# A change to a kernel

A Trainium2 kernel in raw Bass. Each change is traced through the code before it is run; then its result is given, and at the end why.

## The inputs

The reference program's inputs, by name, type and shape:

~~~text
x: float32 [8, 128, 128]
ctx_2048: float32 [8, 128, 256]
itok_Bx1_68_817: int32 [8, 1]
L0_attn_ln_gamma: float32 [128]
L0_attn_ln_beta: float32 [128]
L0_attn_Wq: float32 [128, 1024]
L0_attn_Wk: float32 [128, 1024]
L0_attn_Wv: float32 [128, 1024]
L0_attn_Wo: float32 [1024, 128]
L0_xattn_b: float32 [128]
L0_ffn_router_w: float32 [8, 128]
L0_ffn_gate_w: float32 [8, 256, 128]
L0_ffn_up_w: float32 [8, 256, 128]
L0_ffn_down_w: float32 [8, 128, 256]
~~~

## The kernel

This version passes the check below. Parts that the changes do not touch are left out, as marked.

~~~python
from contextlib import ExitStack
import concourse.bass as bass
from concourse import mybir
F32 = mybir.dt.float32
F32R = mybir.dt.float32r
BF16 = mybir.dt.bfloat16
F16 = mybir.dt.float16
I32 = mybir.dt.int32
ALU = mybir.AluOpType
ACT = mybir.ActivationFunctionType
AX_X = mybir.AxisListType.X
SIZE = {F32: 4, F32R: 4, BF16: 2, F16: 2, I32: 4}
P = 128
B = 8
D = 128
H = 16
DH = 64
HU = 4
UB = H // HU
NU = B * UB
GB = 2
NG = B // GB
TG = H // 2
NT = NG * TG
XH = D // H
PARTS = 3
KROWS = PARTS * PARTS * XH
KMAX = KROWS + 2 * PARTS
KALL = KMAX + PARTS
VC = PARTS * XH + 1
EPS = 1e-5
E = 8
FI = 256
NTOK = B * P
NF = NG * E
PT_LAG, PV_LAG = 2, 3
TAIL = UB - 1 + PV_LAG
XLEAD = 2 * UB
XS = NU - XLEAD
ST_LAG = XLEAD
PX_LAG = ST_LAG + 2
XTAIL = UB - 1 + PX_LAG
X2T = XTAIL + 4
ROUTE = XTAIL + 6
SX_ALT = XLEAD + 2 * (TAIL - UB + 1)
EL_DVE = 16
W0 = NU - UB
F0 = NU + UB * 2
STEPS = F0 + NF + 3
assert UB * (GB - 1) + X2T + 1 < XLEAD + 2 * (F0 - NU)
def x_items(n):
    if n < XS:
        return ()
    return (n - XS,) if n < NU else (XLEAD + 2 * (n - NU), XLEAD + 2 * (n - NU) + 1)
def mask_parts():
    import numpy as np
    rest, out = np.float32(-1e12), []
    for _ in range(PARTS):
        top = np.array([rest], np.float32).view(np.uint32) & np.uint32(0xFFFF0000)
        out.append(float(top.view(np.float32)[0]))
        rest = np.float32(rest - np.float32(out[-1]))
    assert rest == 0
    return out
def decoder_layer(nc, x_in, ctx_in, seq_len, gamma, beta, wq, wk, wv, wo, key_bias, router_w, gate_w, up_w,
                  down_w, out):
    stack = ExitStack()
    with stack:
        sem = lambda name: stack.enter_context(nc.semaphore(name))
        KB = 1024
        base = (nc.sbuf_base + 63) // 64 * 64
        ARENA = 207 * KB
        stack.enter_context(nc.sbuf_tensor("arena", [P, ARENA // 4 + 16], F32))
        def at(name, kb, shape, dt=F32):
            n = SIZE[dt]
            for size in shape[1:]:
                n *= size
            assert kb * KB + n <= ARENA, name
            return nc.alloc_sbuf_tensor_at(name, shape, dt, offset=base + int(kb * KB))
        def shelf(kb, end):
            cur = [kb * KB]
            def put(name, shape, dt=F32):
                n = SIZE[dt]
                for size in shape[1:]:
                    n *= size
                t = nc.alloc_sbuf_tensor_at(name, shape, dt, offset=base + cur[0])
                cur[0] += (n + 31) // 32 * 32
                assert cur[0] <= end * KB, name
                return t
            return put
        X = at("X", 0, [P, B, D])
# ... lines 91 to 94 left out
        CV = at("CV", 16, [P, B, D])
        QP = at("QP", 20, [P, H, NTOK], BF16)
        KP = at("KP", 52, [P, H, NTOK], BF16)
# ... lines 98 to 103 left out
        VP = at("VP", 180, [P, 3, HU * D])
        EX = at("EX", 186, [P, 3, HU * P])
        PTs = at("PTs", 192, [P, 3, HU * P])
        WK = at("WK", 132, [P, H * DH])
        WQ = at("WQ", 136, [P, H * DH])
        WV = at("WV", 140, [P, H * DH])
        WKT = at("WKT", 144, [P, 8, D])
        WVT = at("WVT", 164, [P, 8, D])
        WQBD = at("WQBD", 168, [P, 8, 2, D])
        WOBD = at("WOBD", 186, [P, 8, 2, D])
        XHAT = at("XHAT", 20, [P, B, D])
        XTF = at("XTF", 24, [D, NTOK])
        put = shelf(52, 84)
        CK = put("CK", [P, B, D])
        CKT = put("CKT", [P, B, D])
        KR = put("KR", [D, P])
        KT = put("KT", [D, 2, PARTS, P], BF16)
        BROW = put("BROW", [1, P])
        BRES = put("BRES", [1, P])
        BPT = put("BPT", [1, PARTS, P], BF16)
        SLI = put("SLI", [B, 1], I32)
        SLF = put("SLF", [B, 1])
        KIX = put("KIX", [B, P])
        MPT = put("MPT", [B, PARTS, P], BF16)
        put = shelf(116, 132)
        XV = put("XV", [P, B, H, VC], BF16)
        E32 = put("E32", [P, 2, HU * P])
        PXS = put("PXS", [P, 2, H, VC])
        NMX2 = put("NMX2", [P, 2, H])
        MXT = put("MXT", [H, 2, PARTS, P], BF16)
        MR = put("MR", [H, P])
        WTE = put("WTE", [P, GB, E])
        EH = at("EH", 172, [P, 4, HU * P], F16)
        EL = at("EL", 176, [P, 4, HU * P], F16)
        WH = [at("WGh", 148, [D, E, FI], F32R), at("WUh", 132, [D, E, FI], F32R)]
        WL = [at("WGl", 156, [D, E, FI], F32R), at("WUl", 140, [D, E, FI], F32R)]
        WD = at("WD", 164, [P, E, 2, D])
        GRAW = at("GRAW", 84, [P, 2 * E, D])
        URAW = at("URAW", 92, [P, 2 * E, D])
        DRAW = at("DRAW", 100, [P, E, 2, P])
        X2Th = at("X2Th", 84, [D, NG, GB * P], F32R)
        X2Tl = at("X2Tl", 88, [D, NG, GB * P], F32R)
        SG = at("SG", 92, [P, 2, 2, GB * P])
        HT = at("HT", 96, [P, 2, 2, GB * P])
        Z = at("Z", 100, [P, B, D])
        OUT = at("OUT", 104, [P, B, D])
        put = shelf(108, 116)
        LG, PR, EQ, HOT1, HOT2, WT = (put(n, [P, NG, GB, E]) for n in ("LG", "PR", "EQ", "HOT1", "HOT2", "WT"))
        ROWS = put("ROWS", [P, 8, GB])
        NUM = put("NUM", [P, D])
        XR = put("XR", [P, H])
        put = shelf(198, 207)
        ID = put("ID", [P, P])
        ONES = put("ONES", [P, P], BF16)
        Y = put("Y", [P, 2, D])
        QT = put("QT", [P, 2, PARTS, P], BF16)
        QR = put("QR", [D, P])
        QTN = put("QTN", [P, D])
        GBC = put("GBC", [P, 2])
        HALF = put("HALF", [P, B])
        NMX = put("NMX", [P, 4, HU])
        SUM = put("SUM", [P, 4, HU])
        RCP = put("RCP", [P, 4, HU])
        BST = put("BST", [P, B, 6])
        BMV = put("BMV", [P, B, 2])
        VE = put("VE", [P, B])
        RS = put("RS", [P, B])
        TST = put("TST", [P, 6])
        TMV = put("TMV", [P, 2, 2])
        TVE = put("TVE", [P, 2])
        TRS = put("TRS", [P, 2])
        RW = put("RW", [D, E])
        RWh = put("RWh", [D, E], F32R)
        RWl = put("RWl", [D, E], F32R)
        bank = [stack.enter_context(nc.psum_tensor(f"bank{i}", [P, 512], F32)) for i in range(8)]
        T_BANK, V_BANK, S_BANK, PT_BANK, ACC = 0, 1, (2, 3), 4, 6
        G_BANK, U_BANK, ST_BANK, PX_BANK, SX_BANK, Y_BANK = 0, 1, (2, 3), 4, 5, 6
        sx_bank = lambda x: bank[Y_BANK] if SX_ALT <= x < SX_ALT + 12 and x % 2 else bank[SX_BANK]
        TURNED = bank[7][:, 0:P]
        MX_T = bank[7][0:H, P:2 * P]
        ROUTER = bank[7][:, 2 * P:2 * P + GB * E]
        dram = lambda name, shape, dt: nc.dram_tensor(name, shape, dt, kind="Internal").ap()
        k_rows = dram("k_rows", [PARTS, PARTS, XH * H, NTOK], BF16)
        q_rows = dram("q_rows", [B, PARTS, PARTS, XH * H, P], BF16)
        m_rows = dram("m_rows", [B, PARTS * H, P], BF16)
# ... lines 189 to 203 left out
        m_out = [sem(f"m_out{b}") for b in range(B)]
        m_in = [sem(f"m_in{b}") for b in range(B)]
# ... lines 206 to 210 left out
        def due(n, first, every, count):
            i, off = divmod(n - first, every)
            return i if off == 0 and 0 <= i < count else None
        k_step = lambda b: 2 * b + 3
        q_step = lambda b: UB * b + TAIL + 2
        by_dve = lambda m: m < EL_DVE and m % 2 == 1
        def el_done(m):
            mine = by_dve(m)
            return s["el_dve" if mine else "el_pool"], sum(by_dve(i) == mine for i in range(m + 1))
        @block.sync
        def _(sp):
# ... lines 222 to 235 left out
            def keys_out(b):
                sp.wait_ge(s["kt_done"], b + 1)
                for i in range(PARTS):
                    sp.dma_start(k_rows[i].rearrange("j r k -> r j k")[:, :, b * P:(b + 1) * P],
                                 KT[:, b % 2, :, :]).then_inc(k_out[b % 2], 16)
            def queries(b):
                sp.wait_ge(s["qt_done"], b + 1)
                for j in range(PARTS):
                    sp.dma_start(q_rows[b].rearrange("i j r q -> j r i q")[j], QT[:, b % 2, :, :]).then_inc(q_out[b], 16)
                sp.wait_ge(q_out[b], 16 * PARTS)
                sp.dma_start(QP[0:KROWS, :, b * P:(b + 1) * P],
                             q_rows[b].rearrange("i j (d h) q -> (i j d) h q", h=H)).then_inc(q_in[b], 16)
            def keys_in():
                for i in range(2):
                    sp.wait_ge(k_out[i], 16 * PARTS * B // 2)
                sp.wait_ge(s["rows_out"], 32)
                sp.dma_start(KP[0:KROWS, :, :],
                             k_rows.rearrange("i j (d h) k -> (i j d) h k", h=H)).then_inc(s["kp_in"], 16)
                sp.dma_start(KP[KROWS:KROWS + PARTS, :, :].rearrange("r h (b k) -> r (h b) k", k=P),
                             bias_rows[:, None, :].broadcast_to([PARTS, H * B, P])).then_inc(s["kp_in"], 16)
                for b in range(B):
                    sp.dma_start(KP[KROWS + PARTS:KMAX, :, b * P:(b + 1) * P],
                                 mask_rows[b, :, None, :].broadcast_to([PARTS, H, P])).then_inc(s["kp_in"], 16)
                sp.dma_start(KP[KMAX:KALL, :, :].rearrange("r h (b k) -> r (h b) k", k=P),
                             ONES[0:PARTS, None, :].broadcast_to([PARTS, H * B, P])).then_inc(s["kp_in"], 16)
            sp.wait_ge(s["ones_ready"], 1)
            sp.wait_ge(s["xtl_done"], 2)
            sp.dma_start(QP[KROWS:KMAX, :, :].rearrange("r h (b q) -> r (h b) q", q=P),
                         ONES[0:KMAX - KROWS, None, :].broadcast_to([KMAX - KROWS, H * B, P])).then_inc(s["one_rows"], 16)
            for n in range(STEPS):
                if (b := due(n, k_step(0), 2, B)) is not None:
                    keys_out(b)
                    if b == B - 1:
                        keys_in()
                if (b := due(n, q_step(0), UB, B)) is not None:
                    queries(b)
                if n == TG * (NG - 1):
                    sp.wait_ge(s["t_full"], NT)
                    sp.dma_start(GRAW[:, :, :], gate_w.rearrange("e (c p) h -> p (e c) h", p=P)).then_inc(s["gate_in"], 16)
                    sp.dma_start(URAW[:, :, :], up_w.rearrange("e (c p) h -> p (e c) h", p=P)).then_inc(s["up_in"], 16)
                if n == NU + 2:
                    sp.wait_ge(s["v_full"], NU)
                    sp.dma_start(DRAW[:, :, :, :], down_w.rearrange("e h (c i) -> h e c i", c=2)).then_inc(s["down_in"], 16)
                for x in x_items(n):
                    if (b := due(x, UB, UB, B)) is not None:
                        sp.wait_ge(s["mt_done"], b + 1)
                        sp.dma_start(m_rows[b].rearrange("(p h) q -> h p q", h=H), MXT[:, b % 2, :, :]).then_inc(m_out[b], 16)
                        sp.wait_ge(m_out[b], 16)
                        sp.dma_start(QP[KMAX:KALL, :, b * P:(b + 1) * P],
                                     m_rows[b].rearrange("(p h) q -> p h q", h=H)).then_inc(m_in[b], 16)
                if (grp := due(n, F0 + E + 1, E, NG)) is not None:
                    for b in range(GB * grp, GB * grp + GB):
                        sp.wait_ge(s["out_ready"], b + 1)
                        sp.dma_start(out[b], OUT[:, b, :]).then_inc(s["stored"], 16)
            sp.wait_ge(s["stored"], 16 * B)
        @block.gpsimd
        def _(pool):
            g = nc.gpsimd
            chain = [0]
            def link(ins):
                chain[0] += 1
                ins.then_inc(s["pool_link"], 1)
                pool.wait_ge(s["pool_link"], chain[0])
# ... lines 299 to 319 left out
            def deviation(i):
                pool.wait_ge(s["var_ready"], i + 1)
                g.tensor_tensor(TRS[:, i % 2:i % 2 + 1], TVE[:, i % 2:i % 2 + 1], HALF[:, 0:1],
                                ALU.pow).then_inc(s["rstd_ready"], 1)
            for n in range(STEPS):
                if (b := due(n, TAIL, UB, B)) is not None:
                    deviation(b)
                if n < NU:
                    pool.wait_ge(s["sum_recip"], n + 1)
                    e = EX[:, n % 3, :].rearrange("q (h k) -> q h k", h=HU)
# ... lines 330 to 334 left out
                if n == XS:
                    pool.wait_ge(s["s_full"], TG * (NG - 1))
                    g.memset(XV[:, :, :, VC - 1:VC].rearrange("k b h c -> k (b h) c"), 1.0)
                    g.iota(WTE[:, :, :], pattern=[[0, GB], [-1, E]], base=E, channel_multiplier=0,
                           allow_small_or_imprecise_dtypes=True).then_inc(s["consts"], 1)
                for x in x_items(n):
                    if (b := due(x, UB, UB, B)) is not None:
                        pool.wait_ge(s["mxr_done"], b + 1)
                        link(g.tensor_copy(MXT[:, b % 2, 1, :], MR[:, :]))
                        g.tensor_tensor(MXT[:, b % 2, 2, :], MR[:, :], MXT[:, b % 2, 1, :], ALU.subtract).then_inc(s["mt_done"], 1)
                    m = x - ST_LAG
                    if 0 <= m < NU and not by_dve(m):
# ... lines 347 to 351 left out
                    if (b := due(x, XTAIL, UB, B)) is not None:
# ... lines 353 to 358 left out
                        link(g.tensor_tensor(num, num, part(0), ALU.add))
                    if (b := due(x, XTAIL + 1, UB, B)) is not None:
                        num = NUM[:, :].rearrange("q (h d) -> q h d", h=H)
                        pool.wait_ge(s["num_done"], b + 1)
# ... lines 363 to 366 left out
                        g.tensor_tensor(Y[:, b % 2, :], NUM[:, :], X1[:, b, :], ALU.add).then_inc(s["sums_added"], 1)
                    if (b := due(x, XTAIL + 2, UB, B)) is not None:
                        deviation(B + b)
                if (grp := due(n, F0 + E + 1, E, NG)) is not None:
                    pool.wait_ge(s["last_var"], grp + 1)
                    gb = slice(GB * grp, GB * grp + GB)
                    g.tensor_tensor(RS[:, gb], VE[:, gb], HALF[:, gb], ALU.pow).then_inc(s["last_rstd"], 1)
        @block.scalar
        def _(act):
# ... lines 376 to 380 left out
            def setup(i, out_ap, then):
                act.wait_ge(s["setup_full"], i + 1)
                a.activation(out_ap, sbank(i)[:, :], ACT.Copy).then_inc(then, 1)
            def t_high(t):
                grp, pair = divmod(t, TG)
                act.wait_ge(s["t_full"], t + 1)
                b_ = bank[t % 2] if t < TG else bank[T_BANK]
                a.activation(Th[:, grp % 2, :, 2 * pair:2 * pair + 2, :].rearrange("d b h k -> d h b k"),
                             b_[:, :].rearrange("d (h b k) -> d h b k", h=2, b=GB), ACT.Copy).then_inc(s["th_done"], 1)
            for i in range(2):
                setup(K0 + i, WKT[:, 4 * i:4 * i + 4, :], set_done[K0 + i])
            for i in range(2):
                act.wait_ge(s["xtf_done"], i + 1)
                a.activation(XTh[:, 512 * i:512 * i + 512], XTF[:, 512 * i:512 * i + 512], ACT.Copy).then_inc(s["xth_done"], 1)
            for i in range(4):
                setup(M0 + i, Mh[:, 4 * i:4 * i + 4, :], s["mh_done"])
            for i in range(2):
                setup(WV0 + i, WVT[:, 4 * i:4 * i + 4, :], set_done[WV0 + i])
            for i in range(4):
                t_high(2 * i)
                t_high(2 * i + 1)
                setup(O0 + i, Vh[:, 4 * i:4 * i + 4, :], s["oh_done"])
            values = lambda p: XV[:, :, :, p * XH:(p + 1) * XH].rearrange("k b h d -> k (b h) d")
            raw_values = CV[:, :, :].rearrange("k b (h d) -> k (b h) d", h=H)
            for n in range(STEPS):
                if n in (XS + 1, XS + 3):
                    part = (n - XS) // 2
                    if part:
                        act.wait_ge(s["v0_left"], 1)
                    else:
                        act.wait_ge(s["cv_in"], 16)
                        act.wait_ge(s["s_full"], TG * (NG - 1))
                    a.activation(values(part), raw_values, ACT.Copy).then_inc(s["value_part"], 1)
                if n + TG < NT:
                    t_high(n + TG)
                if n < NU:
                    act.wait_ge(s["max_done"], n + 1)
                    if n >= 3:
                        act.wait_ge(s["pt_full"], n - 2)
                    for j in range(HU):
                        ins = a.activation(EX[:, n % 3, j * P:(j + 1) * P], bank[S_BANK[n % 2]][:, j * P:(j + 1) * P],
                                           ACT.Exp, bias=NMX[:, n % 4, j:j + 1], accum_out=SUM[:, n % 4, j:j + 1])
                    ins.then_inc(s["exp_done"], 1)
                k = n - PT_LAG
                if 0 <= k < NU:
                    act.wait_ge(s["v_full"], k + 1)
                    if k >= 3:
                        act.wait_ge(s["pv_full"], k - 2)
                    a.activation(VP[:, k % 3, :], bank[V_BANK][:, :], ACT.Copy).then_inc(s["v_done"], 1)
                if (b := due(n, k_step(0), 2, B)) is not None:
                    act.wait_ge(s["kt_full"], b + 1)
                    if b >= 2:
                        act.wait_ge(k_out[b % 2], 16 * PARTS * (b // 2))
                    a.activation(KT[:, b % 2, 0, :], TURNED, ACT.Copy).then_inc(s["kh_done"], 1)
                if (b := due(n, q_step(0), UB, B)) is not None:
                    act.wait_ge(s["qt_full"], b + 1)
                    if b >= 2:
                        act.wait_ge(q_out[b - 2], 16 * PARTS)
                    a.activation(QT[:, b % 2, 0, :], TURNED, ACT.Copy, scale=float(XH) ** -0.5).then_inc(s["qh_done"], 1)
                f = n - F0
                if 0 <= f < NF:
                    act.wait_ge(s["g_full"], f + 1)
                    if f >= 2:
                        act.wait_ge(s["hu_done"], f - 1)
                    a.activation(SG[:, f % 2, :, :].rearrange("i c t -> i (c t)"), bank[G_BANK][:, :],
                                 ACT.Tanh, scale=0.5).then_inc(s["tanh_done"], 1)
                for x in x_items(n):
                    if (b := due(x, UB, UB, B)) is not None:
                        act.wait_ge(s["mt_full"], b + 1)
                        if b >= 2:
                            act.wait_ge(m_out[b - 2], 16)
                        a.activation(MXT[:, b % 2, 0, :], MX_T, ACT.Copy).then_inc(s["mxh_done"], 1)
                    if (b := due(x, XTAIL, UB, B)) is not None:
                        act.wait_ge(s["px_full"], UB * b + UB)
                        if b >= 2:
                            act.wait_ge(s["sums_added"], b - 1)
                            act.wait_ge(s["num_done"], b - 1)
                        a.activation(PXS[:, b % 2, :, :].rearrange("q h c -> q (h c)"), bank[PX_BANK][:, 0:H * VC],
                                     ACT.Copy).then_inc(s["px_read"], 1)
                    m = x - ST_LAG
                    if 0 <= m < NU:
                        act.wait_ge(s["st_full"], m + 1)
                        if m >= 4:
# ... lines 464 to 466 left out
                        if m == 0:
                            act.wait_ge(s["s_full"], NU)
                        a.activation(EH[:, m % 4, :], bank[ST_BANK[m % 2]][:, :], ACT.Exp).then_inc(s["eh_done"], 1)
                        a.activation(E32[:, m % 2, :], bank[ST_BANK[m % 2]][:, :], ACT.Exp).then_inc(s["e32_done"], 1)
                    if (b := due(x, X2T, UB, B)) is not None:
                        act.wait_ge(s["x2t_full"], b + 1)
                        grp, half = divmod(b, GB)
                        if b == 0:
                            act.wait_ge(s["w_full"], UB)
                        a.activation(X2Th[:, grp, half * P:(half + 1) * P], TURNED, ACT.Copy).then_inc(s["x2h_done"], 1)
                    if (grp := due(x, UB * (GB - 1) + ROUTE, UB * GB, NG)) is not None:
                        act.wait_ge(s["router_read"], grp + 1)
                        a.activation(PR[:, grp, :, :], LG[:, grp, :, :], ACT.Exp).then_inc(s["route_exp"], 1)
                    if x == x_items(n)[0] and (w := due(n, W0, 1, 3 * UB)) is not None:
                        act.wait_ge(s["w_full"], w + 1)
                        es = slice(2 * (w % 4), 2 * (w % 4) + 2)
                        if w < 8:
                            a.activation(WH[w // 4][:, es, :], bank[T_BANK][:, :].rearrange("h (e i) -> h e i", e=2),
                                         ACT.Copy).then_inc(s["wh_done"], 1)
                        else:
                            a.activation(WD[:, es, :, :], bank[T_BANK][:, :].rearrange("i (e c h) -> i e c h", e=2, c=2),
                                         ACT.Copy, scale=0.5).then_inc(s["w_done"], 1)
        @block.vector
        def _(dve):
            v = nc.vector
            chain = [0]
            def mark(ins):
                chain[0] += 1
                ins.then_inc(s["dve_link"], 1)
            def link(ins):
                mark(ins)
                dve.wait_ge(s["dve_link"], chain[0])
# ... lines 499 to 528 left out
            def low_weights(i, item, high, low_):
                hs = slice(4 * i, 4 * i + 4)
                v.tensor_tensor(low_[:, hs, :], sbank(item)[:, :].rearrange("p (h d) -> p h d", h=4),
                                high[:, hs, :].bitcast(F32), ALU.subtract).then_inc(set_done[item], 1)
            def t_low(t):
                grp, pair = divmod(t, TG)
                dve.wait_ge(s["th_done"], t + 1)
                b_ = bank[t % 2] if t < TG else bank[T_BANK]
                to = lambda T: T[:, grp % 2, :, 2 * pair:2 * pair + 2, :].rearrange("d b h k -> d h b k")
                v.tensor_tensor(to(Tl), b_[:, :].rearrange("d (h b k) -> d h b k", h=2, b=GB), to(Th).bitcast(F32),
                                ALU.subtract).then_inc(s["tl_done"], 1)
# ... lines 540 to 554 left out
            def statistics(i, y):
                link(v.bn_stats(TST[:, :], y))
                link(v.bn_aggr(TMV[:, i % 2, :], TST[:, :]))
                v.tensor_scalar(TVE[:, i % 2:i % 2 + 1], TMV[:, i % 2, 1:2], EPS, None, ALU.add).then_inc(s["var_ready"], 1)
            def normalise(i, to, y):
                dve.wait_ge(s["rstd_ready"], i + 1)
                return v.tensor_scalar(to, y, TMV[:, i % 2, 0:1], TRS[:, i % 2:i % 2 + 1], ALU.subtract, ALU.mult)
            def route(grp, part):
                q = grp
                row = lambda i: ROWS[:, i, :]
                wide = lambda i: ROWS[:, i, :, None].broadcast_to([P, GB, E])
                pr, eq, lg = PR[:, q, :, :], EQ[:, q, :, :], LG[:, q, :, :]
                hots = HOT1[:, q, :, :], HOT2[:, q, :, :]
                dve.wait_ge(s["dve_link"], chain[0])
                if part == 0:
                    dve.wait_ge(s["router_full"], GB * (grp + 1))
                    router = ROUTER.rearrange("t (b e) -> t b e", b=GB)
                    link(v.tensor_reduce(row(0), router, axis=AX_X, op=ALU.max))
                    v.tensor_tensor(lg, router, wide(0), ALU.subtract).then_inc(s["router_read"], 1)
                elif part == 1:
                    dve.wait_ge(s["route_exp"], grp + 1)
                    link(v.tensor_reduce(row(1), pr, axis=AX_X, op=ALU.add))
                    link(v.reciprocal(row(2), row(1)))
                    mark(v.tensor_tensor(pr, pr, wide(2), ALU.mult))
                elif part in (2, 3):
                    k = part - 2
                    src = lg if k else pr
                    dve.wait_ge(s["consts"], 1)
                    link(v.tensor_reduce(row(3 + k), src, axis=AX_X, op=ALU.max))
                    link(v.tensor_tensor(eq, src, wide(3 + k), ALU.is_equal))
                    link(v.tensor_tensor(eq, eq, WTE[:, :, :], ALU.mult))
                    link(v.tensor_reduce(row(5), eq, axis=AX_X, op=ALU.max))
                    if k == 0:
                        link(v.tensor_tensor(hots[0], eq, wide(5), ALU.is_equal))
                        mark(v.scalar_tensor_tensor(lg, hots[0], -2.0, pr, ALU.mult, ALU.add))
                    else:
                        mark(v.tensor_tensor(hots[1], eq, wide(5), ALU.is_equal))
                else:
                    mark(v.tensor_tensor(row(6), row(3), row(4), ALU.add))
                    link(v.tensor_tensor(eq, hots[0], hots[1], ALU.add))
                    mark(v.reciprocal(row(7), row(6)))
                    link(v.tensor_tensor(eq, eq, pr, ALU.mult))
                    v.tensor_tensor(WT[:, q, :, :], eq, wide(7), ALU.mult).then_inc(s["weights_ready"], 1)
            def scores_max(x):
                b, u = unit(x)
                if u == 0 and b >= 2:
                    dve.wait_ge(s["mt_full"], b - 1)
                dve.wait_ge(s["sx_full"], x + 1)
                v.tensor_reduce(NMX2[:, b % 2, HU * u:HU * u + HU],
                                sx_bank(x)[:, :].rearrange("q (h k) -> q h k", h=HU),
                                axis=AX_X, op=ALU.max, negate=True).then_inc(s["maxx_done"], 1)
            def x_item(x):
                m = x - ST_LAG - 1
                if 0 <= m < NU and by_dve(m):
                    dve.wait_ge(s["e32_done"], m + 1)
                    if m >= 4:
                        dve.wait_ge(s["px_full"], m - 3)
                    v.tensor_tensor(EL[:, m % 4, :], E32[:, m % 2, :], EH[:, m % 4, :],
                                    ALU.subtract).then_inc(s["el_dve"], 1)
                if 0 <= x < NU:
                    scores_max(x)
                if (b := due(x, UB, UB, B)) is not None:
                    dve.wait_ge(s["mxh_done"], b + 1)
                    if b:
                        dve.wait_ge(s["mt_done"], b)
                    v.tensor_tensor(MR[:, :], MX_T, MXT[:, b % 2, 0, :], ALU.subtract).then_inc(s["mxr_done"], 1)
                if (b := due(x, XTAIL + 1, UB, B)) is not None:
                    dve.wait_ge(s["px_read"], b + 1)
                    if b:
                        dve.wait_ge(s["sums_added"], b)
                    v.reciprocal(XR[:, :], PXS[:, b % 2, :, VC - 1]).then_inc(s["num_done"], 1)
                if (b := due(x, XTAIL + 2, UB, B)) is not None:
                    dve.wait_ge(s["sums_added"], b + 1)
                    statistics(B + b, Y[:, b % 2, :])
                if (b := due(x, XTAIL + 3, UB, B)) is not None:
                    normalise(B + b, X2[:, b, :], Y[:, b % 2, :]).then_inc(s["x2_normed"], 1)
                if (b := due(x, X2T + 1, UB, B)) is not None:
                    grp, half = divmod(b, GB)
                    dve.wait_ge(s["x2h_done"], b + 1)
                    c = slice(half * P, (half + 1) * P)
                    v.tensor_tensor(X2Tl[:, grp, c], TURNED, X2Th[:, grp, c].bitcast(F32),
                                    ALU.subtract).then_inc(s["x2l_done"], 1)
                for part in range(5):
                    if (grp := due(x, UB * (GB - 1) + ROUTE + part, UB * GB, NG)) is not None:
                        route(grp, part)
            for n in range(STEPS):
                if n < NU:
                    dve.wait_ge(s["s_full"], n + 1)
                    v.tensor_reduce(NMX[:, n % 4, :], bank[S_BANK[n % 2]][:, :].rearrange("q (h k) -> q h k", h=HU),
                                    axis=AX_X, op=ALU.max, negate=True).then_inc(s["max_done"], 1)
                if n + TG < NT:
                    t_low(n + TG)
                k = n - PT_LAG
                if 0 <= k < NU:
                    dve.wait_ge(s["pt_full"], k + 1)
                    if k >= 3:
                        dve.wait_ge(s["pv_full"], k - 2)
                    v.tensor_copy(PTs[:, k % 3, :], bank[PT_BANK][:, :]).then_inc(s["pt_done"], 1)
                if (b := due(n, TAIL + 1, UB, B)) is not None:
                    normalise(b, X1[:, b, :], Y[:, b % 2, :])
# ... lines 655 to 658 left out
                if (b := due(n, TAIL, UB, B)) is not None:
# ... lines 660 to 662 left out
                    statistics(b, Y[:, b % 2, :])
                if (b := due(n, q_step(0), UB, B)) is not None:
                    dve.wait_ge(s["qh_done"], b + 1)
                    v.scalar_tensor_tensor(QR[:, :], TURNED, float(XH) ** -0.5, QT[:, b % 2, 0, :], ALU.mult,
                                           ALU.subtract).then_inc(s["q_read"], 1)
                    dve.wait_ge(s["q_read"], b + 1)
                    link(v.tensor_copy(QT[:, b % 2, 1, :], QR[:, :]))
                    v.tensor_tensor(QT[:, b % 2, 2, :], QR[:, :], QT[:, b % 2, 1, :], ALU.subtract).then_inc(s["qt_done"], 1)
                if (b := due(n, k_step(0), 2, B)) is not None:
# ... lines 672 to 674 left out
                    v.tensor_tensor(KR[:, :], TURNED, KT[:, b % 2, 0, :], ALU.subtract).then_inc(s["kr_done"], 1)
                if n in (XS + 1, XS + 3):
                    part = (n - XS) // 2
                    dve.wait_ge(s["value_part"], part + 1)
                    values = lambda p: XV[:, :, :, p * XH:(p + 1) * XH].rearrange("k b h d -> k (b h) d")
                    raw_values = CV[:, :, :].rearrange("k b (h d) -> k (b h) d", h=H)
                    v.tensor_tensor(values(2) if part else raw_values, raw_values, values(part),
                                    ALU.subtract).then_inc(s["vparts_ready" if part else "v0_left"], 1)
                if n < NU:
                    dve.wait_ge(s["exp_done"], n + 1)
                    v.reciprocal(RCP[:, n % 4, :], SUM[:, n % 4, :]).then_inc(s["sum_recip"], 1)
                items = x_items(n)
                f = n - F0
                if 0 <= f < NF:
                    dve.wait_ge(s["tanh_done"], f + 1)
                    gated = SG[:, f % 2, :, :].rearrange("i c t -> i (c t)")
                    v.scalar_tensor_tensor(gated, gated, 1.0, bank[G_BANK][:, :], ALU.add, ALU.mult).then_inc(s["gated"], 1)
                if items:
                    x_item(items[0])
                if (w := due(n, W0, 1, 2 * UB)) is not None:
                    dve.wait_ge(s["wh_done"], w + 1)
                    es = slice(2 * (w % 4), 2 * (w % 4) + 2)
                    v.tensor_tensor(WL[w // 4][:, es, :], bank[T_BANK][:, :].rearrange("h (e i) -> h e i", e=2),
                                    WH[w // 4][:, es, :].bitcast(F32), ALU.subtract).then_inc(s["w_done"], 1)
                if 0 <= f < NF:
                    dve.wait_ge(s["gated"], f + 1)
                    dve.wait_ge(s["u_full"], f + 1)
                    if f >= 2:
                        dve.wait_ge(s["dn_full"], f - 1)
                    v.tensor_tensor(HT[:, f % 2, :, :].rearrange("i c t -> i (c t)"), bank[U_BANK][:, :], gated,
                                    ALU.mult).then_inc(s["hu_done"], 1)
                if items[1:]:
                    x_item(items[1])
                f = n - F0 - 1
                if 0 <= f < NF:
# ... lines 710 to 720 left out
                    ins.then_inc(s["y_acc"], 1)
                if (grp := due(n, F0 + E, E, NG)) is not None:
                    dve.wait_ge(s["y_acc"], E * (grp + 1))
                    bs = range(GB * grp, GB * grp + GB)
# ... lines 725 to 730 left out
                    v.tensor_scalar(VE[:, bs[0]:bs[0] + GB], BMV[:, bs[0]:bs[0] + GB, 1], EPS, None,
                                    ALU.add).then_inc(s["last_var"], 1)
                if (grp := due(n, F0 + E + 1, E, NG)) is not None:
                    dve.wait_ge(s["last_rstd"], grp + 1)
                    for b in range(GB * grp, GB * grp + GB):
# ... lines 736 to 738 left out
        def _(pe):
            mm = nc.tensor.matmul
            turn = nc.tensor.transpose
            def split_mm(out_ap, ah, al, bh, bl):
                mm(out_ap, ah, bh, start=True, stop=False)
                mm(out_ap, ah, bl, start=False, stop=False)
                return mm(out_ap, al, bh, start=False, stop=True)
            pe.wait_ge(s["ident"], 1)
            def room(i):
                if i >= 4:
                    j = i - 4
                    if X0 <= j < X0 + 2:
                        pe.wait_ge(s["xtf_done"], j - X0 + 1)
                    else:
                        pe.wait_ge(set_done[j], 1)
            def transposes(i, src):
                room(i)
                for j in range(4):
                    ins = turn(sbank(i)[:, j * P:(j + 1) * P], src(j), ID[:, :])
                ins.then_inc(s["setup_full"], 1)
            def weight_product(i0, i, wt, bd):
                room(i0 + i)
                for j in range(2):
                    c = 2 * i + j
                    ins = mm(sbank(i0 + i)[:, 2 * D * j:2 * D * (j + 1)], wt[:, c, :],
                             bd[:, c, :, :].rearrange("p j d -> p (j d)"), start=True, stop=True)
                ins.then_inc(s["setup_full"], 1)
            def t_product(t):
                grp, pair = divmod(t, TG)
                pe.wait_ge(s["xtl_done"], grp // 2 + 1)
                if t < TG:
                    b_ = bank[t % 2]
                    pe.wait_ge(set_done[M0 + pair // 2], 1)
                    if t >= 2:
                        pe.wait_ge(s["tl_done"], t - 1)
                else:
                    b_ = bank[T_BANK]
                    pe.wait_ge(s["tl_done"], t)
                c = slice(grp * GB * P, (grp + 1) * GB * P)
                for j in range(2):
                    h = 2 * pair + j
                    ins = split_mm(b_[:, GB * P * j:GB * P * (j + 1)], Mh[:, h, :], Ml[:, h, :], XTh[:, c], XTl[:, c])
                ins.then_inc(s["t_full"], 1)
            def x_item(n, x):
                if (b := due(x, UB, UB, B)) is not None:
                    pe.wait_ge(s["maxx_done"], UB * (b + 1))
                    if b:
                        pe.wait_ge(s["mxr_done"], b)
                    pe.wait_ge(s["q_read"], sum(q_step(i) <= n for i in range(B)))
                    x2_before = sum(UB * i + X2T < x for i in range(B))
                    if x2_before:
                        pe.wait_ge(s["x2l_done"], x2_before)
                        if x2_before // GB:
                            pe.wait_ge(s["router_read"], x2_before // GB)
                    turn(MX_T, NMX2[:, b % 2, :], ID[:, :]).then_inc(s["mt_full"], 1)
                if 0 <= x < NU:
                    b, u = unit(x)
                    c = slice(b * P, (b + 1) * P)
                    if x == 0:
                        pe.wait_ge(s["kp_in"], 16 * (3 + B))
                        pe.wait_ge(s["one_rows"], 16)
                        pe.wait_ge(set_done[15], 1)
                    elif SX_ALT < x <= SX_ALT + 12:
# ... lines 802 to 807 left out
                    for j in range(HU):
                        h = HU * u + j
                        ins = mm(sx_bank(x)[:, j * P:(j + 1) * P], QP[0:KMAX, h, c], KP[0:KMAX, h, c], start=True, stop=True)
                    ins.then_inc(s["sx_full"], 1)
                m = x - ST_LAG
                if 0 <= m < NU:
                    b, u = unit(m)
                    c = slice(b * P, (b + 1) * P)
                    if m < 2:
                        pe.wait_ge(s["exp_done"], NU - 1 + m)
                    else:
                        pe.wait_ge(s["e32_done"], m - 1)
                    pe.wait_ge(m_in[b], 16)
                    for j in range(HU):
                        h = HU * u + j
                        ins = mm(bank[ST_BANK[m % 2]][:, j * P:(j + 1) * P], KP[0:KALL, h, c], QP[0:KALL, h, c], start=True, stop=True)
                    ins.then_inc(s["st_full"], 1)
                m = x - PX_LAG
                if 0 <= m < NU:
                    b, u = unit(m)
                    pe.wait_ge(*el_done(m))
                    if u == 0:
# ... lines 830 to 834 left out
                        else:
                            pe.wait_ge(s["pt_done"], NU)
                    for j in range(HU):
                        h = HU * u + j
# ... lines 839 to 841 left out
                    ins.then_inc(s["px_full"], 1)
                if (b := due(x, X2T, UB, B)) is not None:
                    pe.wait_ge(s["x2_normed"], b + 1)
                    pe.wait_ge(s["mxr_done"], sum(UB * (i + 1) <= x for i in range(B)))
                    if b:
                        pe.wait_ge(s["x2l_done"], b)
                        if b // GB:
                            pe.wait_ge(s["router_read"], b // GB)
                    else:
                        pe.wait_ge(s["q_read"], B)
                    turn(TURNED, X2[:, b, :], ID[:, :]).then_inc(s["x2t_full"], 1)
                if (b := due(x, X2T + 2, UB, B)) is not None:
                    grp, half = divmod(b, GB)
                    pe.wait_ge(s["x2l_done"], b + 1)
                    pe.wait_ge(s["rw_split"], 2)
                    if grp:
                        pe.wait_ge(s["router_read"], grp)
                    c = slice(half * P, (half + 1) * P)
                    split_mm(ROUTER[:, half * E:(half + 1) * E], X2Th[:, grp, c], X2Tl[:, grp, c],
                             RWh[:, :], RWl[:, :]).then_inc(s["router_full"], 1)
            def expert_in(f, gu):
                grp, e = divmod(f, E)
                if e == 0:
                    pe.wait_ge(s["x2l_done"], GB * (grp + 1))
                if f == 0:
                    pe.wait_ge(s["w_done"], 3 * UB)
                    pe.wait_ge(s["v_done"], NU)
                else:
                    pe.wait_ge(s["hu_done" if gu else "gated"], f)
                for i in range(2):
                    ic = slice(i * P, (i + 1) * P)
                    ins = split_mm(bank[(G_BANK, U_BANK)[gu]][:, i * GB * P:(i + 1) * GB * P], WH[gu][:, e, ic],
                                   WL[gu][:, e, ic], X2Th[:, grp, :], X2Tl[:, grp, :])
                ins.then_inc(s["u_full" if gu else "g_full"], 1)
# ... lines 876 to 899 left out
            for n in range(STEPS):
                if n < NU:
                    b, u = unit(n)
                    c = slice(b * P, (b + 1) * P)
                    grp = b // GB
                    if n < 2:
                        pe.wait_ge(set_done[12 + n], 1)
                    else:
                        pe.wait_ge(s["exp_done"], n - 1)
                    pe.wait_ge(s["tl_done"], TG * grp + 2 * u + 2)
                    t_of = lambda T: T[:, grp % 2, b % GB, HU * u:HU * u + HU, :].rearrange("d h k -> d (h k)")
                    split_mm(bank[S_BANK[n % 2]][:, :], XTh[:, c], XTl[:, c], t_of(Th), t_of(Tl)).then_inc(s["s_full"], 1)
                if n + TG < NT:
                    t_product(n + TG)
                k = n - PT_LAG
                if 0 <= k < NU:
                    b, u = unit(k)
                    c = slice(b * P, (b + 1) * P)
                    if k == 0:
                        pe.wait_ge(s["tl_done"], TG)
                    else:
                        pe.wait_ge(s["v_done"], k)
# ... lines 922 to 932 left out
                k = n - PV_LAG
                if 0 <= k < NU:
                    b, u = unit(k)
                    pe.wait_ge(s["pt_done"], k + 1)
                    pe.wait_ge(s["v_done"], k + 1)
                    if u == 0 and b:
                        pe.wait_ge(s["y_added"], b)
                    for j in range(HU):
                        ins = mm(bank[ACC][:, 0:D], PTs[:, k % 3, j * P:(j + 1) * P], VP[:, k % 3, j * D:(j + 1) * D],
                                 start=u == 0 and j == 0, stop=u == UB - 1 and j == HU - 1)
                    ins.then_inc(s["pv_full"], 1)
                if (b := due(n, k_step(0), 2, B)) is not None:
                    if b:
                        pe.wait_ge(s["kr_done"], b)
                    else:
                        pe.wait_ge(s["ck_turned"], 1)
                    q_before = sum(q_step(i) < n for i in range(B))
                    if q_before:
                        pe.wait_ge(s["q_read"], q_before)
                    turn(TURNED, CKT[:, b, :], ID[:, :]).then_inc(s["kt_full"], 1)
                if (b := due(n, q_step(0), UB, B)) is not None:
                    pe.wait_ge(s["x_normed"], b + 1)
                    pe.wait_ge(s["kr_done"], sum(k_step(i) <= n for i in range(B)))
                    if b:
                        pe.wait_ge(s["q_read"], b)
                    mx_before = sum(UB * (i + 1) < (x_items(n) or (0,))[0] for i in range(B))
                    if mx_before:
                        pe.wait_ge(s["mxr_done"], mx_before)
                    turn(TURNED, QTN[:, :], ID[:, :]).then_inc(s["qt_full"], 1)
                items = x_items(n)
                f = n - F0
                if 0 <= f < NF:
                    expert_in(f, 0)
                if items:
                    x_item(n, items[0])
                if (w := due(n, W0, 1, 3 * UB)) is not None:
                    if w == 0:
                        pe.wait_ge(s["tl_done"], NT)
                    else:
                        pe.wait_ge(s["w_done"], w)
                    pe.wait_ge(s[("gate_in", "up_in", "down_in")[w // 4]], 16)
                    for j in range(4):
                        if w < 8:
# ... lines 976 to 980 left out
                if 0 <= f < NF:
                    expert_in(f, 1)
                if items[1:]:
                    x_item(n, items[1])
                f = n - F0 - 1
                if 0 <= f < NF:
# ... lines 987 to 998 left out
_INS = ["x", "ctx_2048", "itok_Bx1_68_817", "L0_attn_ln_gamma", "L0_attn_ln_beta", "L0_attn_Wq", "L0_attn_Wk",
        "L0_attn_Wv", "L0_attn_Wo", "L0_xattn_b", "L0_ffn_router_w", "L0_ffn_gate_w", "L0_ffn_up_w", "L0_ffn_down_w"]
def kernel(**inputs):
# ... lines 1002 to 1006 left out
    for name in _INS:
        a = np.ascontiguousarray(inputs[name])
        arrays[f"in_{name}"] = a
        args.append(nc.dram_tensor(f"in_{name}", a.shape, mybir.dt.from_np(a.dtype), kind="ExternalInput").ap())
    args.append(nc.dram_tensor("out_0", (B, P, D), F32, kind="ExternalOutput").ap())
# ... lines 1012 to 1015 left out
~~~

## The check

Each version is built for the chip and then run in the instruction-level simulator with its race detector on. The run must end, and the outputs must be finite and agree with the reference within bounds. A version can fail by a data race, a semaphore race, a deadlock, NaN or inf, wrong values, a read of memory that it has not written, or a refusal by the build. The simulator fills memory that was never written with NaN and refuses most reads of bytes that still belong to an earlier tile. The race detector takes semaphore waits and drains, with what follows from them, as order. Queue order serves between TensorE's matmuls and transposes, except in the row-tile case below; on another engine it does not order a compute instruction's write after an earlier compute instruction's read, whatever the distance. It also counts as data races, when nothing orders them, two engines on one PSUM bank and 32-partition quadrant, reads included; two matmuls from different row tiles of one tiling mode into one bank and quadrant; and two Pool instructions in which different Q7 cores both read or both write the same 16 partitions, the cores being counted from each operand's start partition. A wait on an engine's compute instruction covers its earlier compute instructions. Most reads of SBUF or PSUM bytes last written under another tensor's name are refused, padding included.

## Change 1, to the kernel above

~~~diff
--- before.py
+++ after.py
@@ -40,8 +40,8 @@
 ST_LAG = XLEAD
 PX_LAG = ST_LAG + 2
 XTAIL = UB - 1 + PX_LAG
-X2T = XTAIL + 4
-ROUTE = XTAIL + 6
+X2T = XTAIL + 5
+ROUTE = XTAIL + 8
 SX_ALT = XLEAD + 2 * (TAIL - UB + 1)
 EL_DVE = 16
 W0 = NU - UB
@@ -279,10 +279,8 @@
                 for x in x_items(n):
                     if (b := due(x, UB, UB, B)) is not None:
                         sp.wait_ge(s["mt_done"], b + 1)
-                        sp.dma_start(m_rows[b].rearrange("(p h) q -> h p q", h=H), MXT[:, b % 2, :, :]).then_inc(m_out[b], 16)
-                        sp.wait_ge(m_out[b], 16)
-                        sp.dma_start(QP[KMAX:KALL, :, b * P:(b + 1) * P],
-                                     m_rows[b].rearrange("(p h) q -> p h q", h=H)).then_inc(m_in[b], 16)
+                        for p in range(PARTS):
+                            sp.dma_start(QP[KMAX + p:KMAX + p + 1, :, b * P:(b + 1) * P], MXT[0:H, b % 2, p, :]).then_inc(m_in[b], 16)
                 if (grp := due(n, F0 + E + 1, E, NG)) is not None:
                     for b in range(GB * grp, GB * grp + GB):
                         sp.wait_ge(s["out_ready"], b + 1)
@@ -400,6 +398,12 @@
                 t_high(2 * i)
                 t_high(2 * i + 1)
                 setup(O0 + i, Vh[:, 4 * i:4 * i + 4, :], s["oh_done"])
+            def maxima_high(x):
+                if (b := due(x, UB, UB, B)) is not None:
+                    act.wait_ge(s["mt_full"], b + 1)
+                    if b >= 2:
+                        act.wait_ge(m_in[b - 2], 16 * PARTS)
+                    a.activation(MXT[:, b % 2, 0, :], MX_T, ACT.Copy).then_inc(s["mxh_done"], 1)
             values = lambda p: XV[:, :, :, p * XH:(p + 1) * XH].rearrange("k b h d -> k (b h) d")
             raw_values = CV[:, :, :].rearrange("k b (h d) -> k (b h) d", h=H)
             for n in range(STEPS):
@@ -413,6 +417,8 @@
                     a.activation(values(part), raw_values, ACT.Copy).then_inc(s["value_part"], 1)
                 if n + TG < NT:
                     t_high(n + TG)
+                if XS <= n < NU:
+                    maxima_high(n - XS)
                 if n < NU:
                     act.wait_ge(s["max_done"], n + 1)
                     if n >= 3:
@@ -445,11 +451,8 @@
                     a.activation(SG[:, f % 2, :, :].rearrange("i c t -> i (c t)"), bank[G_BANK][:, :],
                                  ACT.Tanh, scale=0.5).then_inc(s["tanh_done"], 1)
                 for x in x_items(n):
-                    if (b := due(x, UB, UB, B)) is not None:
-                        act.wait_ge(s["mt_full"], b + 1)
-                        if b >= 2:
-                            act.wait_ge(m_out[b - 2], 16)
-                        a.activation(MXT[:, b % 2, 0, :], MX_T, ACT.Copy).then_inc(s["mxh_done"], 1)
+                    if n >= NU:
+                        maxima_high(x)
                     if (b := due(x, XTAIL, UB, B)) is not None:
                         act.wait_ge(s["px_full"], UB * b + UB)
                         if b >= 2:
@@ -635,13 +638,16 @@
                     v.tensor_tensor(X2Tl[:, grp, c], TURNED, X2Th[:, grp, c].bitcast(F32),
                                     ALU.subtract).then_inc(s["x2l_done"], 1)
                 for part in range(5):
-                    if (grp := due(x, UB * (GB - 1) + ROUTE + part, UB * GB, NG)) is not None:
+                    if (grp := due(x, UB * (GB - 1) + ROUTE + (part + 1) // 2, UB * GB, NG)) is not None:
                         route(grp, part)
             for n in range(STEPS):
                 if n < NU:
                     dve.wait_ge(s["s_full"], n + 1)
                     v.tensor_reduce(NMX[:, n % 4, :], bank[S_BANK[n % 2]][:, :].rearrange("q (h k) -> q h k", h=HU),
                                     axis=AX_X, op=ALU.max, negate=True).then_inc(s["max_done"], 1)
+                items = x_items(n)
+                if items and n < NU:
+                    x_item(items[0])
                 if n + TG < NT:
                     t_low(n + TG)
                 k = n - PT_LAG
@@ -683,13 +689,12 @@
                 if n < NU:
                     dve.wait_ge(s["exp_done"], n + 1)
                     v.reciprocal(RCP[:, n % 4, :], SUM[:, n % 4, :]).then_inc(s["sum_recip"], 1)
-                items = x_items(n)
                 f = n - F0
                 if 0 <= f < NF:
                     dve.wait_ge(s["tanh_done"], f + 1)
                     gated = SG[:, f % 2, :, :].rearrange("i c t -> i (c t)")
                     v.scalar_tensor_tensor(gated, gated, 1.0, bank[G_BANK][:, :], ALU.add, ALU.mult).then_inc(s["gated"], 1)
-                if items:
+                if items and n >= NU:
                     x_item(items[0])
                 if (w := due(n, W0, 1, 2 * UB)) is not None:
                     dve.wait_ge(s["wh_done"], w + 1)
@@ -784,12 +789,13 @@
                     pe.wait_ge(s["maxx_done"], UB * (b + 1))
                     if b:
                         pe.wait_ge(s["mxr_done"], b)
-                    pe.wait_ge(s["q_read"], sum(q_step(i) <= n for i in range(B)))
+                    pe.wait_ge(s["q_read"], sum(q_step(i) < n + (n >= NU) for i in range(B)))
                     x2_before = sum(UB * i + X2T < x for i in range(B))
                     if x2_before:
                         pe.wait_ge(s["x2l_done"], x2_before)
-                        if x2_before // GB:
-                            pe.wait_ge(s["router_read"], x2_before // GB)
+                    routed = sum(UB * i + X2T + 3 < x for i in range(B)) // GB
+                    if routed:
+                        pe.wait_ge(s["router_read"], routed)
                     turn(MX_T, NMX2[:, b % 2, :], ID[:, :]).then_inc(s["mt_full"], 1)
                 if 0 <= x < NU:
                     b, u = unit(x)
@@ -817,7 +823,7 @@
                         pe.wait_ge(s["exp_done"], NU - 1 + m)
                     else:
                         pe.wait_ge(s["e32_done"], m - 1)
-                    pe.wait_ge(m_in[b], 16)
+                    pe.wait_ge(m_in[b], 16 * PARTS)
                     for j in range(HU):
                         h = HU * u + j
                         ins = mm(bank[ST_BANK[m % 2]][:, j * P:(j + 1) * P], KP[0:KALL, h, c], QP[0:KALL, h, c], start=True, stop=True)
@@ -850,10 +856,11 @@
                     else:
                         pe.wait_ge(s["q_read"], B)
                     turn(TURNED, X2[:, b, :], ID[:, :]).then_inc(s["x2t_full"], 1)
-                if (b := due(x, X2T + 2, UB, B)) is not None:
+                if (b := due(x, X2T + 3, UB, B)) is not None:
                     grp, half = divmod(b, GB)
                     pe.wait_ge(s["x2l_done"], b + 1)
                     pe.wait_ge(s["rw_split"], 2)
+                    pe.wait_ge(s["mxr_done"], min(B, (x - 1) // UB))
                     if grp:
                         pe.wait_ge(s["router_read"], grp)
                     c = slice(half * P, (half + 1) * P)
@@ -909,6 +916,9 @@
                     pe.wait_ge(s["tl_done"], TG * grp + 2 * u + 2)
                     t_of = lambda T: T[:, grp % 2, b % GB, HU * u:HU * u + HU, :].rearrange("d h k -> d (h k)")
                     split_mm(bank[S_BANK[n % 2]][:, :], XTh[:, c], XTl[:, c], t_of(Th), t_of(Tl)).then_inc(s["s_full"], 1)
+                items = x_items(n)
+                if items and n < NU:
+                    x_item(n, items[0])
                 if n + TG < NT:
                     t_product(n + TG)
                 k = n - PT_LAG
@@ -955,15 +965,14 @@
                     pe.wait_ge(s["kr_done"], sum(k_step(i) <= n for i in range(B)))
                     if b:
                         pe.wait_ge(s["q_read"], b)
-                    mx_before = sum(UB * (i + 1) < (x_items(n) or (0,))[0] for i in range(B))
+                    mx_before = sum(UB * (i + 1) < (x_items(n) or (0,))[0] + (n < NU) for i in range(B))
                     if mx_before:
                         pe.wait_ge(s["mxr_done"], mx_before)
                     turn(TURNED, QTN[:, :], ID[:, :]).then_inc(s["qt_full"], 1)
-                items = x_items(n)
                 f = n - F0
                 if 0 <= f < NF:
                     expert_in(f, 0)
-                if items:
+                if items and n >= NU:
                     x_item(n, items[0])
                 if (w := due(n, W0, 1, 3 * UB)) is not None:
                     if w == 0:
~~~

### Trace

1. The hunks, in order.
- `X2T` 17→18, `ROUTE` 19→21.
- SP: the DRAM trip `m_rows` with `m_out` becomes three SBUF-to-SBUF DMAs, one per part, MXT to one QP partition, all on `m_in[b]`.
- ACT: `maxima_high` is defined, waiting `m_in[b-2]` ≥ 48. It is called before the exps for n in 24..31, and inside the x loop for n ≥ 32.
- DVE: route parts move to `(part+1)//2`; `x_item(items[0])` moves up for n < NU.
- PE: `q_read` count, the new `routed`, `m_in` ≥ 48, router matmul at X2T+3 with a new `mxr_done` wait, x_item moved up for n < NU, and a new `mx_before`. Bank 7 holds TURNED, MX_T and ROUTER.

2. Constants: UB=4, NU=32, XS=24, XLEAD=8, XTAIL=13, F0=40. The assert gives 4+18+1 = 23 < 8+16 = 24, so it holds. For n ≥ 32, x is 8+2(n-32) and the next one.

3. The new DMAs. The destination `QP[KMAX+p:KMAX+p+1, :, b*P:(b+1)*P]` is [1,16,128] in bf16, partitions 78..80. The source `MXT[0:H, b % 2, p, :]` is [16,128] in bf16. Both hold 2048 elements in order (h, q), and no cast occurs. The destination's heads step inside one partition and the source's heads are dim 0, so each side takes partitions from dim 0 alone, as the Trainium skill's DMA page demands. Ranks differ by a leading 1. Does the builder refuse that? No printed line settles it, so it stays a small risk. Values match the old route: row p, head h.

4. Is the source complete? SP waits `mt_done` b+1, incremented by Pool's part 2. Pool linked part 1 before it, and had waited `mxr_done`. DVE's MR write waited `mxh_done`, which is ACT's part 0. All three parts are ordered.
Reuse of slot b%2: ACT waits `m_in[b-2]` ≥ 48, all three DMAs at 16 each. Pool's parts 1 and 2 follow through `mxh_done` and `mxr_done`. A partial count cannot satisfy 48, because it is the total, so the sharing hazard on the DMA page does not arise.

5. Does the consumer see QP rows 78..80? ST reads `QP[0:KALL, h, c]` after `m_in[b]` ≥ 48. SX matmuls read only 0..77, disjoint partitions. For b=0 the DMAs belong to x=4, n=28, and ST m=0 is at x=8, n=32. `m_out` keeps no waiter in the printed lines.

6. Early trips of the moved item. n=24, x=0: PE issues S(24), then x_item(24,0), which waits `kp_in` ≥ 176, `one_rows` and `set_done[15]`. SP issued `keys_in` at step 17 and needs nothing from step 24. DVE reduces S(24), then waits `sx_full` 1. NMX2 lies in the 116 KB shelf, whose earlier tenant is in left-out lines. Pool releases that shelf at `s_full` ≥ 24, and DVE has passed `s_full` ≥ 25 before its first NMX2 write. That ordering survives the move.

7. n=28, x=4. PE waits `exp_done` 27 for S, then `maxx_done` 4, given by DVE at step 27. The `q_read` count is q_step (8,12,16,20,24) < 28, so 5; the turn for q_step(5)=28 now comes later in the step. ACT's `maxima_high(4)` precedes its exp and needs only `mt_full` 1. DVE runs max(28), scores_max(4), then waits `mxh_done` 1. Could ACT and DVE hold each other? ACT needs PE, PE needs steps up to 27, DVE needs PE and ACT's copy. There is no cycle.
The Q turn at n=28 counts 4 < 4+1, so it waits `mxr_done` 1. ACT and DVE have then both left bank 7. Counting q_step(5) in the MX turn would have deadlocked, but the strict test leaves it out.

8. n=32, x=8: the old order holds. Q turn: 4 < 8 gives 1. MX turn: q_step < 33 gives 7, including the turn just issued. n=36, x=16: Q turn waits 3, covering x=4,8,12, and MX waits 8. Both are reachable.
At n=25 and 27, PE does not wait on ACT's value part of the same step before its x_item. PE's SX bank wait for x>0 is partly in left-out lines; the printed DVE reduction supplies one `maxx_done` per x, one step before the next item.

9. Bank 7 in the tail. MX turns at x=4..32 step 4; X2 turns at 18,22,26..; X2 low reads at 19,23,27..; router matmuls at 21,25,29..; router read at 25,33...
x=21: `mxr_done` min(8,5)=5, MX turns at 4..20, all read; `x2l_done` 1.
x=24: x2_before counts 18,22 → 2, given at x=23. `routed` counts 21 < 24 → 1//2 = 0. No router reader exists yet.
x=25: `mxr_done` 6, `x2l_done` 2, then DVE part 0 with `router_full` 2. ACT's reads at 22 and 24 are behind those waits.
x=26: X2 turn b=2 waits `router_read` 1 and `mxr_done` 6.
x=28: x2_before 3, given at 27; `routed` 2//2 = 1, given at 25.
x=32: x2_before 4, given at 31; `routed` 3//2 = 1. x=34: `router_read` 2, given at 33.
No ACT and DVE reads of bank 7 overlap, and every PE wait listed here is met by an earlier item.

10. Do the interleaved turns damage the router values? Each router output is one `split_mm` begun with `start=True` and not interrupted on the PE queue. By the Trainium skill's PSUM page, a later start clears bits, not data, so columns 256..263 keep b=0 while b=1 and the MX turn at 24 run.

11. Route parts for group 0: x=25,26,26,27,27. ACT's exp is at x = 4+21 = 25 after `router_read`; DVE part 1 at 26 waits `route_exp` 1. Each part opens with `dve.wait_ge(s["dve_link"], chain[0])`, so part 2 sees part 1's `mark`, and part 4 sees part 3's hots. Part 2's rewrite of `lg` comes after `route_exp`, hence after ACT's read. Reused ROWS are covered by later link waits and, for row 0, by the `router_read` wait before the next router matmul. WT is still ready at x=27, n=41, the same x as before (4+19+4).

12. Experts: f=0 at n=40 waits `x2l_done` 2, produced at x=23, n=39. For group 1, n=48 waits 4, from x=31, n=43. The first X2Th write, x=18 at n=37, still waits `w_full` 4, so GRAW is finished.

13. Weighing. Orders, counts and bank 7 hand-offs close on printed lines. The riskiest new access is the direct DMA from MXT into QP, closed by `pe.wait_ge(m_in[b], 16 * PARTS)` and ACT's matching wait. What remains is a possible refusal over [1,16,128] against [16,128], and the left-out lines. The forecast is a pass.

Verdict before the run: it passes the check (chance of passing: 80 in 100).

### Result

The version passed the check.

## Why change 1 passed

A near version deadlocked:

~~~text
DeadlockException: Deadlock detected!
simulate(): machine quiescent with 10 timeline(s) still parked — deadlock:
  Core 0: DVE waits for PE, PE waits for DVE.
  Core 0: DVE is stuck at I-2127 (TensorReduce, kernel.py:606): sx_full (Sem163) is 24 and must be >= 25. PE I-4361 (Matmult, kernel.py:815) would add 1, but comes 5 instructions after I-4355, where PE is stuck; 7 more instructions would add to it.
  Core 0: PE is stuck at I-4355 (Matmult, kernel.py:798): router_read (Sem182) is 0 and must be >= 1. DVE I-2142 (TensorTensor, kernel.py:576) would add 1, but comes 9 instructions after I-2127, where DVE is stuck; 3 more instructions would add to it.
[cut]
~~~

From that version to this one:

~~~diff
--- before.py
+++ after.py
@@ -794,6 +794,7 @@
                     if x2_before:
                         pe.wait_ge(s["x2l_done"], x2_before)
-                        if x2_before // GB:
-                            pe.wait_ge(s["router_read"], x2_before // GB)
+                    routed = sum(UB * i + X2T + 3 < x for i in range(B)) // GB
+                    if routed:
+                        pe.wait_ge(s["router_read"], routed)
                     turn(MX_T, NMX2[:, b % 2, :], ID[:, :]).then_inc(s["mt_full"], 1)
                 if 0 <= x < NU:
~~~

The near version breaks at the bank 7 wait before the MX turn. With `X2T` = 18 and `ROUTE` = 21, group 0's two X2 turns fall at x=18 and 22. Its router products fall at x=21 and 25, and DVE's read at x=25.

At x=24 the near version takes `x2_before` = 2, so `x2_before // GB` = 1. PE then waits for `router_read` 1 before the score products of x=24. DVE sits in `scores_max(24)`, needing `sx_full` 25, and its route part 0 lies behind that on its own queue. The message shows this ring: `sx_full` is 24, `router_read` is 0, and each missing increment sits behind the place where its engine is stuck. The second router product, at x=25, is also behind PE's wait.

The passing line `routed = sum(UB * i + X2T + 3 < x for i in range(B)) // GB` counts router products. At x=24 that is 1 // 2 = 0, and at x=28 it is 2 // 2 = 1, which DVE gave at x=25.

In the kernel before the change the old count was safe: X2 turns at 17 and 21 and the router read at x=23 all came before x=24.

Rule, from the code and the message: a queue must not wait for an increment that needs its own later instructions.

The trace in hindsight. The forecast was right. Step 9 decided it: at x=24 it recounted `x2_before` 2 but `routed` 0, and placed the router read at 25. It did not spell out the ring that the old count would close.

Step 8 is false in "one step before the next item": from n=32 two items share a step, x=8 and 9 both at n=32. Its remark on the SX bank wait rested on left-out lines, as did step 6 on the shelf's earlier tenant.

Step 3's doubt, [1,16,128] against [16,128], was open; the pass settles that the builder takes it and that the values agree in simulation. A chip was not run.

To carry over. When a pipeline stage is moved later than the turns that a wait's count is derived from, recount the wait at each trip and check that the awaited increment needs nothing queued behind it on the waiting engine.
